# First full version of the four-layer pre-norm GNN kernel, written in raw Bass with hand-placed semaphores on five engines

A Trainium2 kernel in raw Bass, reviewed for correctness before it was run.

## The reference

~~~python
import numpy as np
import jax
import jax.numpy as jnp
def _softmax(x, axis=-1):
    return jax.nn.softmax(x, axis=axis)
def _gelu(x):
    return jax.nn.gelu(x, approximate=True)
def _silu(x):
    return jax.nn.silu(x)
def _sigmoid(x):
    return jax.nn.sigmoid(x)
def _layernorm(x, axis=-1, eps=1e-05):
    m = jnp.mean(x, axis=axis, keepdims=True)
    v = jnp.var(x, axis=axis, keepdims=True)
    return (x - m) / jnp.sqrt(v + eps)
def _scatter_add(tgt, idx, src, axis=0):
    return tgt.at[idx].add(src)
def _segment_sum(src, seg, n):
    return jax.ops.segment_sum(src, seg, n)
kernel_name = 'mk_gnn_preln_d4_gnn_r32_ed6efc'
def setup_inputs(seed: int=0):
    np.random.seed(seed)
    _w = jnp.asarray
    def _rec_inputs():
        import jax
        import jax.numpy as jnp
        _gk = jax.random.key(seed)
        x = -0.0003713 + 1 * jax.random.normal(jax.random.fold_in(_gk, 1), (3125, 128), jnp.float32)
        src = jax.random.randint(jax.random.fold_in(_gk, 2), (100000,), 0, 3125, jnp.int32)
        dst = jnp.minimum((3125 * jax.random.uniform(jax.random.fold_in(_gk, 3), (100000,)) ** 2.0).astype(jnp.int32), 99999)
        _o = jnp.argsort(dst, stable=True)
        src = src[_o]
        dst = dst[_o]
        edge_type_8 = jax.random.randint(jax.random.fold_in(_gk, 13), (100000,), 0, 8, jnp.int32)
        edge_weight = jax.random.uniform(jax.random.fold_in(_gk, 14), (100000,), jnp.float32, 0.0, 1)
        return (x, src, dst, edge_type_8, edge_weight)
    x, src, dst, edge_type_8, edge_weight = _rec_inputs()
    def _L0_gnn_setup():
        import jax, jax.numpy as jnp
        import numpy as np
        N = 3125
        E = 50000
        D_IN = 128
        D_H = 128
        D_OUT = 128
        def _init_linear(key, out_dim, in_dim):
            bound = 1.0 / np.sqrt(in_dim)
            return jax.random.uniform(key, (out_dim, in_dim), jnp.float32, -bound, bound)
        def _sage_conv(x, src, dst, Wl, bl, Wr):
            msg = x[src]
            agg = jax.ops.segment_sum(msg, dst, num_segments=N)
            deg = jax.ops.segment_sum(jnp.ones((src.shape[0],), x.dtype), dst, num_segments=N)
            mean = agg / jnp.maximum(deg, 1.0)[:, None]
            return mean @ Wl.T + bl + x @ Wr.T
        key = jax.random.key(seed)
        ks = jax.random.split(key, 12)
        x = jax.random.normal(ks[0], (N, D_IN), jnp.float32)
        edge_index = jax.random.randint(ks[1], (2, E), 0, N, jnp.int32)
        dims = [(D_H, D_IN), (D_H, D_H), (D_OUT, D_H)]
        inp = {'x': x, 'edge_index': edge_index}
        for i, (do, di) in enumerate(dims):
            inp[f'Wl{i}'] = _init_linear(ks[2 + 3 * i], do, di)
            inp[f'bl{i}'] = jnp.zeros((do,), jnp.float32)
            inp[f'Wr{i}'] = _init_linear(ks[3 + 3 * i], do, di)
        return inp
    _L0_gnn_all = _L0_gnn_setup()
    _L0_gnn_in = {k: v for k, v in _L0_gnn_all.items() if k in ('Wl0', 'bl0', 'Wr0', 'Wl1', 'bl1', 'Wr1', 'Wl2', 'bl2', 'Wr2')}
    del _L0_gnn_all
    def _L1_gnn_setup():
        import jax, jax.numpy as jnp
        import numpy as np
        N_NODES = 3125
        N_EDGES = 18750
        H = 128
        T = 8
        L = 2
        def _gru_cell(x, h, wih, whh, bih, bhh):
            gi = x @ wih.T + bih
            gh = h @ whh.T + bhh
            i_r, i_z, i_n = jnp.split(gi, 3, axis=-1)
            h_r, h_z, h_n = jnp.split(gh, 3, axis=-1)
            r = jax.nn.sigmoid(i_r + h_r)
            z = jax.nn.sigmoid(i_z + h_z)
            n = jnp.tanh(i_n + r * h_n)
            return (1.0 - z) * n + z * h
        key = jax.random.key(seed)
        ks = jax.random.split(key, 12)
        s = 1.0 / np.sqrt(H)
        inp = {'node_features': jax.random.normal(ks[0], (N_NODES, H), dtype=jnp.float32), 'edge_index': jax.random.randint(ks[1], (2, N_EDGES), 0, N_NODES, dtype=jnp.int64), 'edge_type': jax.random.randint(ks[2], (N_EDGES,), 0, T, dtype=jnp.int64), 'node_proj_w': jax.random.uniform(ks[3], (H, H), jnp.float32, -s, s), 'node_proj_b': jax.random.uniform(ks[4], (H,), jnp.float32, -s, s), 'edge_W': jax.random.uniform(ks[5], (L, T, H, H), jnp.float32, -s, s), 'edge_b': jax.random.uniform(ks[6], (L, T, H), jnp.float32, -s, s), 'gru_wih': jax.random.uniform(ks[7], (L, 3 * H, H), jnp.float32, -s, s), 'gru_whh': jax.random.uniform(ks[8], (L, 3 * H, H), jnp.float32, -s, s), 'gru_bih': jax.random.uniform(ks[9], (L, 3 * H), jnp.float32, -s, s), 'gru_bhh': jax.random.uniform(ks[10], (L, 3 * H), jnp.float32, -s, s), 'out_w': jax.random.uniform(ks[11], (H, H), jnp.float32, -s, s), 'out_b': jnp.zeros((H,), jnp.float32)}
        return inp
    _L1_gnn_all = _L1_gnn_setup()
    _L1_gnn_in = {k: v for k, v in _L1_gnn_all.items() if k in ('node_proj_w', 'node_proj_b', 'edge_W', 'edge_b', 'gru_wih', 'gru_whh', 'gru_bih', 'gru_bhh', 'out_w', 'out_b')}
    del _L1_gnn_all
    def _L2_gnn_setup():
        import jax, jax.numpy as jnp
        import numpy as np
        N_NODES = 3125
        N_EDGES = 50000
        D = 128
        N_LAYERS = 3
        def _sage_layer(x, src, dst, wl, wr, b):
            msg = x[src]
            agg = jax.ops.segment_sum(msg, dst, num_segments=N_NODES)
            cnt = jax.ops.segment_sum(jnp.ones((src.shape[0],), x.dtype), dst, num_segments=N_NODES)
            mean = agg / jnp.maximum(cnt, 1.0)[:, None]
            return mean @ wl + x @ wr + b
        key = jax.random.key(seed)
        k_x, k_e, k_wl, k_wr = jax.random.split(key, 4)
        x = jax.random.normal(k_x, (N_NODES, D), dtype=jnp.float32)
        edge_index = jax.random.randint(k_e, (2, N_EDGES), 0, N_NODES, dtype=jnp.int64)
        scale = 1.0 / np.sqrt(D)
        Wl = jax.random.uniform(k_wl, (N_LAYERS, D, D), jnp.float32, -scale, scale)
        Wr = jax.random.uniform(k_wr, (N_LAYERS, D, D), jnp.float32, -scale, scale)
        b = jnp.zeros((N_LAYERS, D), jnp.float32)
        return {'x': x, 'edge_index': edge_index, 'Wl': Wl, 'Wr': Wr, 'b': b}
    _L2_gnn_all = _L2_gnn_setup()
    _L2_gnn_in = {k: v for k, v in _L2_gnn_all.items() if k in ('Wl', 'Wr', 'b')}
    del _L2_gnn_all
    def _L3_gnn_setup():
        import jax, jax.numpy as jnp
        import numpy as np
        N_NODES = 3125
        key = jax.random.key(seed)
        k1, k2, k3, k4, k5 = jax.random.split(key, 5)
        node_emb = jax.random.normal(k1, (3125, 128), dtype=jnp.float32)
        edge_weight = jax.random.uniform(k2, (50000,), dtype=jnp.float32)
        src = jax.random.randint(k3, (50000,), 0, 3125, dtype=jnp.int32)
        dst = jax.random.randint(k4, (50000,), 0, 3125, dtype=jnp.int32)
        W = jax.random.normal(k5, (128, 128), dtype=jnp.float32) * (1.0 / np.sqrt(128))
        return {'node_emb': node_emb, 'edge_weight': edge_weight, 'src': src, 'dst': dst, 'W': W}
    _L3_gnn_all = _L3_gnn_setup()
    _L3_gnn_in = {k: v for k, v in _L3_gnn_all.items() if k in ('W',)}
    del _L3_gnn_all
    return {'x': x, 'src': src, 'dst': dst, 'edge_type_8': edge_type_8, 'edge_weight': edge_weight, 'L0_gnn_Wl0': _L0_gnn_in['Wl0'], 'L0_gnn_bl0': _L0_gnn_in['bl0'], 'L0_gnn_Wr0': _L0_gnn_in['Wr0'], 'L0_gnn_Wl1': _L0_gnn_in['Wl1'], 'L0_gnn_bl1': _L0_gnn_in['bl1'], 'L0_gnn_Wr1': _L0_gnn_in['Wr1'], 'L0_gnn_Wl2': _L0_gnn_in['Wl2'], 'L0_gnn_bl2': _L0_gnn_in['bl2'], 'L0_gnn_Wr2': _L0_gnn_in['Wr2'], 'L1_gnn_node_proj_w': _L1_gnn_in['node_proj_w'], 'L1_gnn_node_proj_b': _L1_gnn_in['node_proj_b'], 'L1_gnn_edge_W': _L1_gnn_in['edge_W'], 'L1_gnn_edge_b': _L1_gnn_in['edge_b'], 'L1_gnn_gru_wih': _L1_gnn_in['gru_wih'], 'L1_gnn_gru_whh': _L1_gnn_in['gru_whh'], 'L1_gnn_gru_bih': _L1_gnn_in['gru_bih'], 'L1_gnn_gru_bhh': _L1_gnn_in['gru_bhh'], 'L1_gnn_out_w': _L1_gnn_in['out_w'], 'L1_gnn_out_b': _L1_gnn_in['out_b'], 'L2_gnn_Wl': _L2_gnn_in['Wl'], 'L2_gnn_Wr': _L2_gnn_in['Wr'], 'L2_gnn_b': _L2_gnn_in['b'], 'L3_gnn_W': _L3_gnn_in['W']}
def reference(x, src, dst, edge_type_8, edge_weight, L0_gnn_Wl0, L0_gnn_bl0, L0_gnn_Wr0, L0_gnn_Wl1, L0_gnn_bl1, L0_gnn_Wr1, L0_gnn_Wl2, L0_gnn_bl2, L0_gnn_Wr2, L1_gnn_node_proj_w, L1_gnn_node_proj_b, L1_gnn_edge_W, L1_gnn_edge_b, L1_gnn_gru_wih, L1_gnn_gru_whh, L1_gnn_gru_bih, L1_gnn_gru_bhh, L1_gnn_out_w, L1_gnn_out_b, L2_gnn_Wl, L2_gnn_Wr, L2_gnn_b, L3_gnn_W):
    import jax
    import jax.numpy as jnp
    def _L0_gnn_ref(x, edge_index, Wl0, bl0, Wr0, Wl1, bl1, Wr1, Wl2, bl2, Wr2):
        import jax, jax.numpy as jnp
        import numpy as np
        N = 3125
        E = 50000
        D_IN = 128
        D_H = 128
        D_OUT = 128
        def _init_linear(key, out_dim, in_dim):
            bound = 1.0 / np.sqrt(in_dim)
            return jax.random.uniform(key, (out_dim, in_dim), jnp.float32, -bound, bound)
        def _sage_conv(x, src, dst, Wl, bl, Wr):
            msg = x[src]
            agg = jax.ops.segment_sum(msg, dst, num_segments=N)
            deg = jax.ops.segment_sum(jnp.ones((src.shape[0],), x.dtype), dst, num_segments=N)
            mean = agg / jnp.maximum(deg, 1.0)[:, None]
            return mean @ Wl.T + bl + x @ Wr.T
        src, dst = (edge_index[0], edge_index[1])
        h = jax.nn.relu(_sage_conv(x, src, dst, Wl0, bl0, Wr0))
        h = jax.nn.relu(_sage_conv(h, src, dst, Wl1, bl1, Wr1))
        return _sage_conv(h, src, dst, Wl2, bl2, Wr2)
    def _L1_gnn_ref(node_features, edge_index, edge_type, node_proj_w, node_proj_b, edge_W, edge_b, gru_wih, gru_whh, gru_bih, gru_bhh, out_w, out_b):
        import jax, jax.numpy as jnp
        import numpy as np
        N_NODES = 3125
        N_EDGES = 18750
        H = 128
        T = 8
        L = 2
        def _gru_cell(x, h, wih, whh, bih, bhh):
            gi = x @ wih.T + bih
            gh = h @ whh.T + bhh
            i_r, i_z, i_n = jnp.split(gi, 3, axis=-1)
            h_r, h_z, h_n = jnp.split(gh, 3, axis=-1)
            r = jax.nn.sigmoid(i_r + h_r)
            z = jax.nn.sigmoid(i_z + h_z)
            n = jnp.tanh(i_n + r * h_n)
            return (1.0 - z) * n + z * h
        num_nodes = node_features.shape[0]
        src, dst = (edge_index[0], edge_index[1])
        h = jax.nn.relu(node_features @ node_proj_w.T + node_proj_b)
        for l in range(L):
            trans = jnp.einsum('nh,tdh->tnd', h, edge_W[l])
            msgs = trans[edge_type, src]
            agg = jax.ops.segment_sum(msgs, dst, num_segments=num_nodes)
            h = _gru_cell(agg, h, gru_wih[l], gru_whh[l], gru_bih[l], gru_bhh[l])
            h = jax.nn.relu(h)
        return h @ out_w.T + out_b
    def _L2_gnn_ref(x, edge_index, Wl, Wr, b):
        import jax, jax.numpy as jnp
        import numpy as np
        N_NODES = 3125
        N_EDGES = 50000
        D = 128
        N_LAYERS = 3
        def _sage_layer(x, src, dst, wl, wr, b):
            msg = x[src]
            agg = jax.ops.segment_sum(msg, dst, num_segments=N_NODES)
            cnt = jax.ops.segment_sum(jnp.ones((src.shape[0],), x.dtype), dst, num_segments=N_NODES)
            mean = agg / jnp.maximum(cnt, 1.0)[:, None]
            return mean @ wl + x @ wr + b
        src, dst = (edge_index[0], edge_index[1])
        h = x
        for i in range(N_LAYERS - 1):
            h = jax.nn.relu(_sage_layer(h, src, dst, Wl[i], Wr[i], b[i]))
        h = _sage_layer(h, src, dst, Wl[-1], Wr[-1], b[-1])
        return h
    def _L3_gnn_ref(node_emb, edge_weight, src, dst, W):
        import jax, jax.numpy as jnp
        import numpy as np
        N_NODES = 3125
        msg = node_emb[src] * edge_weight[:, None]
        agg = jax.ops.segment_sum(msg, dst, num_segments=N_NODES)
        return agg @ W.T
    edge_index = jnp.stack([src, dst])
    h = jnp.maximum(_layernorm(x, axis=-1), 0.0)
    x = x + _L0_gnn_ref(h, edge_index, L0_gnn_Wl0, L0_gnn_bl0, L0_gnn_Wr0, L0_gnn_Wl1, L0_gnn_bl1, L0_gnn_Wr1, L0_gnn_Wl2, L0_gnn_bl2, L0_gnn_Wr2)
    h = jnp.maximum(_layernorm(x, axis=-1), 0.0)
    x = x + _L1_gnn_ref(h, edge_index, edge_type_8, L1_gnn_node_proj_w, L1_gnn_node_proj_b, L1_gnn_edge_W, L1_gnn_edge_b, L1_gnn_gru_wih, L1_gnn_gru_whh, L1_gnn_gru_bih, L1_gnn_gru_bhh, L1_gnn_out_w, L1_gnn_out_b)
    h = jnp.maximum(_layernorm(x, axis=-1), 0.0)
    x = x + _L2_gnn_ref(h, edge_index, L2_gnn_Wl, L2_gnn_Wr, L2_gnn_b)
    h = jnp.maximum(_layernorm(x, axis=-1), 0.0)
    x = x + _L3_gnn_ref(h, edge_weight, src, dst, L3_gnn_W)
    return x
_drawn_inputs = setup_inputs
def setup_inputs(seed=0):
    import zlib
    import numpy as np
    out = dict(_drawn_inputs(seed))
    spreads = {'L0_gnn_bl0': (0.0, 0.325),
     'L0_gnn_bl1': (0.0, 0.1),
     'L0_gnn_bl2': (0.0, 0.1),
     'L1_gnn_out_b': (0.0, 0.1),
     'L2_gnn_b': (0.0, 0.1)}
    factors = {'L1_gnn_node_proj_b': 4.556,
     'L1_gnn_gru_whh': 3.201,
     'L1_gnn_gru_bih': 4.441,
     'L1_gnn_gru_bhh': 8.0}
    for name, (base, spread) in spreads.items():
        noise = np.random.default_rng([zlib.crc32(name.encode()), seed]).standard_normal(out[name].shape)
        drawn = base * np.exp(spread * noise) if base else spread * noise
        out[name] = jnp.asarray(drawn.astype(out[name].dtype))
    for name, factor in factors.items():
        out[name] = (out[name] * factor).astype(out[name].dtype)
    return out
~~~

## The kernel

A first version; none has passed the check yet.

The kernel runs all ten edge aggregations of the four GNN layers on one core. Source rows are gathered by indirect DMA, and each group of 1,000 sorted edges is summed into PSUM by one-hot matmuls over only the node blocks that the group touches. Node features stay in SBUF in both row and transposed form. The SAGE, typed GRU and weighted layers, the layer norms and the residuals are pipelined between the engines with explicit semaphores. The gather, one-hot and table buffers are double-buffered so that GpSimd, VectorE, TensorE and the DMA queues overlap.

~~~python
from contextlib import ExitStack
import concourse.bass as bass
from concourse import mybir
F32 = mybir.dt.float32
BF16 = mybir.dt.bfloat16
I32 = mybir.dt.int32
U32 = mybir.dt.uint32
ALU = mybir.AluOpType
ACT = mybir.ActivationFunctionType
AX = mybir.AxisListType
N, E, H, T = 3125, 100000, 128, 8
PT = 125
NB = N // PT
NTILE = E // PT
G = 8
NG = NTILE // G
EPS = 1e-5
CHUNKS = [(4 * j, min(4, NB - 4 * j)) for j in range((NB + 3) // 4)]
NC = len(CHUNKS)
BANK = 512
DEG, SAGE, TYPED, WEIGHTED = "deg", "sage", "typed", "weighted"
ROUNDS = [DEG, SAGE, SAGE, SAGE, TYPED, TYPED, SAGE, SAGE, SAGE, WEIGHTED]
def gnn_program(nc, a, out):
    ctx = ExitStack()
    with ctx:
        def sb(name, shape, dt=F32):
            return ctx.enter_context(nc.sbuf_tensor(name, shape, dt))
        def sem(name):
            return ctx.enter_context(nc.semaphore(name))
        def sems(name, keys):
            return {k: sem(f"{name}{k}") for k in keys}
        node_table = nc.dram_tensor("node_table", (N, H), F32).ap()
        typed_table = nc.dram_tensor("typed_table", (N * T, H), F32).ap()
        bound_scratch = nc.dram_tensor("bound_scratch", (NG, 2), I32).ap()
        dst_i = sb("dst_i", [PT, NTILE], I32)
        src_i = sb("src_i", [PT, NTILE], I32)
        typ_i = sb("typ_i", [PT, NTILE], I32)
        dst_f = sb("dst_f", [PT, NTILE])
        typed_i = sb("typed_i", [PT, NTILE], I32)
        scaled_src = sb("scaled_src", [PT, NTILE])
        weight = sb("weight", [PT, NTILE])
        dst_rows = sb("dst_rows", [NG, G * PT], I32)
        bound_f = sb("bound_f", [NG, 2])
        bound_i = sb("bound_i", [NG, 2], I32)
        bounds = sb("bounds", [1, 2 * NG], I32)
        node_id = sb("node_id", [PT, N])
        ring = sb("ring", [PT, 2 * G], U32)
        msg = sb("msg", [PT, 2 * G, H])
        onehot = sb("onehot", [PT, 2 * G, PT])
        x_rows = sb("x_rows", [PT, NB, H])
        h_rows = sb("h_rows", [PT, NB, H])
        hT = [sb(f"hT{i}", [H, N]) for i in range(2)]
        aggT = sb("aggT", [H, N])
        rdeg = sb("rdeg", [H, N])
        table_stage = sb("table_stage", [PT, 2, T * H])
        gate_r = sb("gate_r", [H, 2, 4 * PT])
        gate_z = sb("gate_z", [H, 2, 4 * PT])
        gate_n = sb("gate_n", [H, 2, 4 * PT])
        stats = sb("stats", [PT, NB, 6])
        moments = sb("moments", [PT, NB, 2])
        std = sb("std", [PT, NB])
        rstd = sb("rstd", [PT, NB])
        w_sage = sb("w_sage", [H, 12, H])
        b_col = sb("b_col", [H, 5])
        b_row = sb("b_row", [1, 3 * H])
        w_typed = sb("w_typed", [H, 2 * T * H])
        w_gru = sb("w_gru", [H, 2, 2, 3 * H])
        b_gru = sb("b_gru", [H, 2, 2, 3])
        b_rz = sb("b_rz", [H, 2, 2])
        w_misc = sb("w_misc", [H, 3, H])
        ones = sb("ones", [PT, H])
        eps_col = sb("eps_col", [PT, 1])
        zeros = sb("zeros", [1, BANK], BF16)
        ident = sb("ident", [H, H])
        psum = ctx.enter_context(nc.psum_tensor("psum", [H, 8 * BANK], F32))
        def bank(j):
            return psum[:, j * BANK:(j + 1) * BANK]
        def acc(j):
            n = CHUNKS[j][1]
            return bank(j)[:, 0:n * H].rearrange("p (b c) -> p b c", c=H)[:, :, 0:PT]
        def cols(t, j):
            b, n = CHUNKS[j]
            return t[:, b * PT:(b + n) * PT]
        def cols3(t, j):
            return cols(t, j).rearrange("p (b c) -> p b c", c=PT)
        spare = bank(7)[0:1, BANK - 1:BANK]
        NR = len(ROUNDS)
        gather_rounds = [r for r in range(NR) if ROUNDS[r] != DEG]
        first = {"L0": 1, "L1": 4, "L2": 6, "L3": 9}
        s_edges, s_x, s_weights, s_bounds = sem("s_edges"), sem("s_x"), sem("s_weights"), sem("s_bounds")
        s_bound_out, s_bound_in = sem("s_bound_out"), sem("s_bound_in")
        s_const = sem("s_const")
        s_ids = sem("s_ids")
        s_typed_idx = sem("s_typed_idx")
        s_dve, s_act = sem("s_dve"), sem("s_act")
        s_ring = sem("s_ring")
        s_free = [sem(f"s_free{h}") for h in range(2)]
        s_onehot = [sem(f"s_onehot{h}") for h in range(2)]
        s_onehot_used = [sem(f"s_onehot_used{h}") for h in range(2)]
        s_gathered = {r: [sem(f"s_gathered{r}_{h}") for h in range(2)] for r in gather_rounds}
        s_table = sems("s_table", gather_rounds)
        s_summed = sems("s_summed", range(NR))
        s_evac = sems("s_evac", range(NR))
        s_lin = sems("s_lin", range(NR))
        s_new = sems("s_new", range(NR))
        s_trans = sems("s_trans", range(NR))
        s_rows = sems("s_rows", range(NR))
        s_var = sems("s_var", range(4))
        s_std = sems("s_std", range(4))
        s_norm = sems("s_norm", range(4))
        s_normT = sems("s_normT", range(3))
        s_normed = sems("s_normed", range(3))
        s_proj, s_projed = sem("s_proj"), sem("s_projed")
        s_tab, s_tab_a, s_tab_v = (sems(n, range(2)) for n in ("s_tab", "s_tab_a", "s_tab_v"))
        s_act1, s_dve1, s_act2 = (sems(n, range(2)) for n in ("s_act1_", "s_dve1_", "s_act2_"))
        s_fin = sems("s_fin", range(4))
        s_res = sems("s_res", range(4))
        s_out = sem("s_out")
        block = ctx.enter_context(nc.Block())
        hT_of = {1: 0, 2: 1, 3: 0, 4: 1, 5: 0, 6: 0, 7: 1, 8: 0}
        LAST = {"L0": 3, "L1": 5, "L2": 8, "L3": 9}
        layer_of = {LAST[k]: n for n, k in enumerate(LAST)}
        sage_w = {1: 0, 2: 2, 3: 4, 6: 6, 7: 8, 8: 10}
        bias_col = {1: 0, 2: 1, 6: 2, 7: 3}
        bias_row = {3: 0, 8: 1}
        @block.sync
        def _(sp):
            sp.dma_start(dst_rows[:], a["dst_rows"]).then_inc(s_bounds, 16)
            sp.dma_start(dst_i[:], a["dst_t"]).then_inc(s_edges, 16)
            sp.dma_start(src_i[:], a["src_t"]).then_inc(s_edges, 16)
            sp.dma_start(x_rows[:], a["x"].rearrange("(t p) f -> p t f", p=PT)).then_inc(s_x, 16)
            sp.dma_start(typ_i[:], a["typ_t"]).then_inc(s_edges, 16)
            sp.dma_start(weight[:], a["weight_t"]).then_inc(s_edges, 16)
            sp.wait_ge(s_typed_idx, 1)
            sp.dma_start(bound_scratch, bound_i[:]).then_inc(s_bound_out, 16)
            sp.wait_ge(s_bound_out, 16)
            sp.dma_start(bounds[:], bound_scratch.rearrange("(a g) c -> a (g c)", a=1)).then_inc(s_bound_in, 16)
            def store_norm(n, r):
                sp.wait_ge(s_norm[n], 1)
                sp.dma_start(node_table.rearrange("(t p) f -> p t f", p=PT), h_rows[:]).then_inc(s_table[r], 16 * NC)
            def store_rows(r):
                for j, (b, n) in enumerate(CHUNKS):
                    sp.wait_ge(s_rows[r - 1], j + 1)
                    sp.dma_start(node_table[b * PT:(b + n) * PT, :].rearrange("(t p) f -> p t f", p=PT),
                                 h_rows[:, b:b + n, :]).then_inc(s_table[r], 16)
            def store_typed(layer, r):
                view = typed_table.rearrange("(b p t) f -> b p (t f)", p=PT, t=T)
                for b in range(NB):
                    sp.wait_ge(s_tab_a[layer], b + 1)
                    sp.wait_ge(s_tab_v[layer], b + 1)
                    sp.dma_start(view[b], table_stage[:, b % 2, :]).then_inc(s_table[r], 16)
            store_norm(0, 1)
            store_rows(2)
            store_rows(3)
            store_typed(0, 4)
            store_typed(1, 5)
            store_norm(2, 6)
            store_rows(7)
            store_rows(8)
            store_norm(3, 9)
            for j, (b, n) in enumerate(CHUNKS):
                sp.wait_ge(s_res[3], j + 1)
                sp.dma_start(out[b * PT:(b + n) * PT, :].rearrange("(t p) f -> p t f", p=PT),
                             x_rows[:, b:b + n, :]).then_inc(s_out, 16)
            sp.wait_ge(s_out, 16 * NC)
        @block.gpsimd
        def _(pool):
            pool.iota(node_id[:], pattern=[[1, N]], base=0, channel_multiplier=0,
                      allow_small_or_imprecise_dtypes=True).then_inc(s_ids, 1)
            pool.memset(ident[:], 0.0).then_inc(s_const, 1)
            pool.wait_ge(s_const, 1)
            pool.affine_select(out=ident[:], in_=ident[:], compare_op=ALU.not_equal, fill=1.0, base=0,
                               pattern=[[-1, H]], channel_multiplier=1).then_inc(s_const, 1)
            pool.wait_ge(s_edges, 64)
            copies = pool.alloc_register("ring_copies")
            pool.reg_mov(copies, 1)
            def gather_round(r, table, index):
                stores = NB if ROUNDS[r] == TYPED else NC
                at = r * (NG // 2)
                pool.wait_ge(s_table[r], 16 * stores)
                with pool.Fori(0, NG // 2) as i:
                    for h in range(2):
                        pool.wait_ge(s_free[h], i + (at + 1))
                        lo = h * G
                        pool.tensor_copy(ring[:, lo:lo + G], index[:, bass.ds(i * (2 * G) + lo, G)]).then_inc(s_ring, 1)
                        pool.wait_ge(s_ring, pool.snap(copies, min_val=1))
                        pool.reg_add(copies, copies, 1)
                        for u in range(lo, lo + G):
                            pool.indirect_dma_start(
                                msg[:, u, :], None, table,
                                bass.IndirectOffsetOnAxis(ap=ring[:, u:u + 1], axis=0),
                            ).then_inc(s_gathered[r][h], 16)
            pool.wait_ge(s_typed_idx, 1)
            for r in gather_rounds:
                if ROUNDS[r] == TYPED:
                    gather_round(r, typed_table, typed_i)
                else:
                    gather_round(r, node_table, src_i)
        @block.vector
        def _(dve):
            chain = [0]
            def link(ins):
                chain[0] += 1
                ins.then_inc(s_dve, 1)
                dve.wait_ge(s_dve, chain[0])
            nc.vector.memset(zeros[:], 0.0)
            nc.vector.memset(eps_col[:], EPS)
            nc.vector.memset(ones[:], 1.0).then_inc(s_const, 1)
            dve.wait_ge(s_bounds, 16)
            nc.vector.tensor_reduce(bound_f[:, 0:1], dst_rows[:], AX.X, ALU.min)
            link(nc.vector.tensor_reduce(bound_f[:, 1:2], dst_rows[:], AX.X, ALU.max))
            half = float(PT // 2)
            link(nc.vector.tensor_scalar(bound_f[:, 0:1], bound_f[:, 0:1], -half, 1.0 / PT, ALU.add, ALU.mult))
            link(nc.vector.tensor_scalar(bound_f[:, 1:2], bound_f[:, 1:2], PT - half, 1.0 / PT, ALU.add, ALU.mult))
            nc.vector.tensor_scalar(bound_i[:, 0:1], bound_f[:, 0:1], 0.0, NB - 1.0, ALU.max, ALU.min)
            nc.vector.tensor_scalar(bound_i[:, 1:2], bound_f[:, 1:2], 1.0, float(NB), ALU.max, ALU.min)
            dve.wait_ge(s_edges, 64)
            nc.vector.tensor_copy(dst_f[:], dst_i[:])
            link(nc.vector.tensor_scalar(scaled_src[:], src_i[:], float(T), None, ALU.mult))
            nc.vector.tensor_tensor(typed_i[:], scaled_src[:], typ_i[:], ALU.add).then_inc(s_typed_idx, 1)
            pairs = [dve.alloc_register(f"dve_pairs{h}") for h in range(2)]
            for h in range(2):
                dve.reg_mov(pairs[h], 0)
            def layer_norm(n):
                if n == 0:
                    dve.wait_ge(s_x, 16)
                else:
                    dve.wait_ge(s_res[n - 1], NC)
                with dve.Fori(0, NB) as t:
                    last = nc.vector.bn_stats(stats[:, bass.ds(t, 1), :].rearrange("p t s -> p (t s)"),
                                              x_rows[:, bass.ds(t, 1), :].rearrange("p t f -> p (t f)"))
                link(nc.vector.engine_nop() if False else nc.vector.memset(eps_col[:], EPS))
                for t in range(NB):
                    last = nc.vector.bn_aggr(moments[:, t, :], stats[:, t, :])
                last.then_inc(s_var[n], 1)
                dve.wait_ge(s_std[n], 1)
                link(nc.vector.reciprocal(rstd[:], std[:]))
                for t in range(NB):
                    last = nc.vector.tensor_scalar(h_rows[:, t, :], x_rows[:, t, :], moments[:, t, 0:1],
                                                   rstd[:, t:t + 1], ALU.subtract, ALU.mult)
                link(last)
                nc.vector.tensor_scalar(h_rows[:], h_rows[:], 0.0, None, ALU.max).then_inc(s_norm[n], 1)
            def onehots(r):
                with dve.Fori(0, NG // 2) as i:
                    for h in range(2):
                        lo = h * G
                        low = dve.value_load(bounds[0:1, bass.ds(i * 4 + 2 * h, 1)], min_val=0, max_val=NB - 1)
                        high = dve.value_load(bounds[0:1, bass.ds(i * 4 + 2 * h + 1, 1)], min_val=1, max_val=NB)
                        with dve.Fori(low, high) as b:
                            dve.reg_add(pairs[h], pairs[h], 1)
                            dve.wait_ge(s_onehot_used[h], dve.snap(pairs[h], min_val=1))
                            ids = node_id[:, None, bass.ds(b * PT, PT)].to_broadcast([PT, G, PT])
                            mine = dst_f[:, bass.ds(i * (2 * G) + lo, G), None].to_broadcast([PT, G, PT])
                            put = onehot[:, lo:lo + G, :]
                            if ROUNDS[r] != WEIGHTED:
                                nc.vector.tensor_tensor(put, ids, mine, ALU.is_equal).then_inc(s_onehot[h], 1)
                            else:
                                for s in range(G):
                                    k = bass.ds(i * (2 * G) + lo + s, 1)
                                    last = nc.vector.tensor_scalar(
                                        onehot[:, lo + s, :], node_id[:, bass.ds(b * PT, PT)], dst_f[:, k],
                                        weight[:, k], ALU.is_equal, ALU.mult)
                                last.then_inc(s_onehot[h], 1)
            def evacuate(r):
                dve.wait_ge(s_summed[r], 1)
                for j in range(NC):
                    if ROUNDS[r] == SAGE:
                        nc.vector.tensor_tensor(cols3(aggT, j), acc(j), cols3(rdeg, j), ALU.mult).then_inc(s_evac[r], 1)
                    else:
                        nc.vector.tensor_copy(cols3(aggT, j), acc(j)).then_inc(s_evac[r], 1)
            def rows_out(r):
                for j, (b, n) in enumerate(CHUNKS):
                    dve.wait_ge(s_trans[r], j + 1)
                    nc.vector.tensor_copy(h_rows[:, b:b + n, :],
                                          bank(j)[0:PT, 0:n * H].rearrange("p (t f) -> p t f", f=H)).then_inc(s_rows[r], 1)
            def residual(layer):
                for j, (b, n) in enumerate(CHUNKS):
                    dve.wait_ge(s_fin[layer], j + 1)
                    nc.vector.tensor_tensor(x_rows[:, b:b + n, :], x_rows[:, b:b + n, :],
                                            bank(j)[0:PT, 0:n * H].rearrange("p (t f) -> p t f", f=H),
                                            ALU.add).then_inc(s_res[layer], 1)
            def typed_half(layer):
                for b in range(NB):
                    dve.wait_ge(s_tab[layer], b + 1)
                    if b >= 2:
                        dve.wait_ge(s_table[4 + layer], 16 * (b - 1))
                    nc.vector.tensor_copy(table_stage[:, b % 2, BANK:2 * BANK],
                                          bank(2 * (b % 4) + 1)[0:PT, :]).then_inc(s_tab_v[layer], 1)
            def gru(layer, r):
                old, new = hT[hT_of[r]], hT[1 - hT_of[r]]
                def first_part(j):
                    q, n = j % 2, CHUNKS[j][1] * PT
                    dve.wait_ge(s_act1[layer], j + 1)
                    link(nc.vector.tensor_tensor(gate_r[:, q, 0:n], gate_r[:, q, 0:n], gate_n[:, q, 0:n], ALU.mult))
                    nc.vector.tensor_tensor(gate_r[:, q, 0:n], gate_r[:, q, 0:n], bank(4 * q + 2)[:, 0:n],
                                            ALU.add).then_inc(s_dve1[layer], 1)
                def second_part(j):
                    q, n = j % 2, CHUNKS[j][1] * PT
                    dve.wait_ge(s_act2[layer], j + 1)
                    link(nc.vector.tensor_tensor(cols(new, j), cols(old, j), gate_n[:, q, 0:n], ALU.subtract))
                    link(nc.vector.tensor_tensor(cols(new, j), cols(new, j), gate_z[:, q, 0:n], ALU.mult))
                    link(nc.vector.tensor_tensor(cols(new, j), cols(new, j), gate_n[:, q, 0:n], ALU.add))
                    nc.vector.tensor_scalar(cols(new, j), cols(new, j), 0.0, None, ALU.max).then_inc(s_new[r], 1)
                for j in range(NC + 1):
                    if j < NC:
                        first_part(j)
                    if j:
                        second_part(j - 1)
            dve.wait_ge(s_weights, 16 * 9)
            nc.vector.tensor_tensor(b_rz[:], b_gru[:, :, 0, 0:2], b_gru[:, :, 1, 0:2], ALU.add).then_inc(s_const, 1)
            layer_norm(0)
            dve.wait_ge(s_ids, 1)
            dve.wait_ge(s_bound_in, 16)
            onehots(0)
            dve.wait_ge(s_summed[0], 1)
            for j in range(NC):
                last = nc.vector.tensor_scalar(cols3(rdeg, j), acc(j), 1.0, None, ALU.max)
                last.then_inc(s_evac[0], 1)
            dve.wait_ge(s_evac[0], NC)
            link(nc.vector.reciprocal(rdeg[:], rdeg[:]))
            for r in (1, 2):
                onehots(r)
                evacuate(r)
                rows_out(r)
            onehots(3)
            evacuate(3)
            residual(0)
            layer_norm(1)
            typed_half(0)
            onehots(4)
            evacuate(4)
            gru(0, 4)
            typed_half(1)
            onehots(5)
            evacuate(5)
            gru(1, 5)
            residual(1)
            layer_norm(2)
            for r in (6, 7):
                onehots(r)
                evacuate(r)
                rows_out(r)
            onehots(8)
            evacuate(8)
            residual(2)
            layer_norm(3)
            onehots(9)
            evacuate(9)
            residual(3)
        @block.tensor
        def _(pe):
            pairs = [pe.alloc_register(f"pe_pairs{h}") for h in range(2)]
            groups = [pe.alloc_register(f"pe_groups{h}") for h in range(2)]
            for h in range(2):
                pe.reg_mov(pairs[h], 0)
            pe.wait_ge(s_const, 4)
            pe.wait_ge(s_bound_in, 16)
            for h in range(2):
                pe.sem_inc(s_onehot_used[h], 1)
                pe.sem_inc(s_free[h], 1)
            def sum_round(r):
                for h in range(2):
                    pe.reg_mov(groups[h], 1)
                for j in range(NC):
                    nc.tensor.matmul(bank(j), zeros[:, 0:H], zeros[:], start=True, stop=False)
                with pe.Fori(0, NG // 2) as i:
                    for h in range(2):
                        lo = h * G
                        low = pe.value_load(bounds[0:1, bass.ds(i * 4 + 2 * h, 1)], min_val=0, max_val=NB - 1)
                        high = pe.value_load(bounds[0:1, bass.ds(i * 4 + 2 * h + 1, 1)], min_val=1, max_val=NB)
                        if ROUNDS[r] != DEG:
                            pe.wait_ge(s_gathered[r][h], pe.snap(groups[h], min_val=1) * (16 * G))
                            pe.reg_add(groups[h], groups[h], 1)
                        with pe.Fori(low, high) as b:
                            pe.reg_add(pairs[h], pairs[h], 1)
                            pe.wait_ge(s_onehot[h], pe.snap(pairs[h], min_val=1))
                            for s in range(lo, lo + G):
                                what = ones[:] if ROUNDS[r] == DEG else msg[:, s, :]
                                last = nc.tensor.matmul(psum[:, bass.ds(b * H, PT)], what, onehot[:, s, :],
                                                        start=False, stop=False)
                            last.then_inc(s_onehot_used[h], 1)
                        nc.tensor.matmul(spare, zeros[:, 0:1], zeros[:, 0:1], start=True, stop=True).then_inc(s_free[h], 1)
                for j in range(NC):
                    last = nc.tensor.matmul(bank(j), zeros[:, 0:H], zeros[:], start=False, stop=True)
                last.then_inc(s_summed[r], 1)
            def transpose_norm(n):
                pe.wait_ge(s_norm[n], 1)
                for j, (b, m) in enumerate(CHUNKS):
                    for t in range(m):
                        last = nc.tensor.transpose(bank(j)[:, t * PT:(t + 1) * PT], h_rows[:, b + t, :], ident[0:PT, 0:PT])
                    last.then_inc(s_normT[n], 1)
            def sage_mid(r):
                old, new, w = hT[hT_of[r]], hT[1 - hT_of[r]], sage_w[r]
                for j, (b, m) in enumerate(CHUNKS):
                    pe.wait_ge(s_evac[r], j + 1)
                    o = bank(j)[:, 0:m * PT]
                    nc.tensor.matmul(o, w_sage[:, w, :], cols(aggT, j), start=True, stop=False)
                    nc.tensor.matmul(o, w_sage[:, w + 1, :], cols(old, j), start=False, stop=True).then_inc(s_lin[r], 1)
                for j, (b, m) in enumerate(CHUNKS):
                    pe.wait_ge(s_new[r], j + 1)
                    for t in range(m):
                        last = nc.tensor.transpose(bank(j)[0:PT, t * H:(t + 1) * H],
                                                   new[:, (b + t) * PT:(b + t + 1) * PT], ident[:])
                    last.then_inc(s_trans[r], 1)
            def final_rows(layer, ready, terms, bias):
                ready()
                for j, (b, m) in enumerate(CHUNKS):
                    for t in range(m):
                        o = bank(j)[0:PT, t * H:(t + 1) * H]
                        for n, (x, w) in enumerate(terms):
                            last = nc.tensor.matmul(o, x[:, (b + t) * PT:(b + t + 1) * PT], w, start=n == 0,
                                                    stop=bias is None and n == len(terms) - 1)
                        if bias is not None:
                            last = nc.tensor.matmul(o, ones[0:1, 0:PT], bias, start=False, stop=True)
                    last.then_inc(s_fin[layer], 1)
            def typed_products(layer, cur, ready):
                ready()
                for b in range(NB):
                    if b >= 4:
                        pe.wait_ge(s_tab_a[layer], b - 3)
                        pe.wait_ge(s_tab_v[layer], b - 3)
                    for q in range(2):
                        last = nc.tensor.matmul(bank(2 * (b % 4) + q)[0:PT, :], cur[:, b * PT:(b + 1) * PT],
                                                w_typed[:, (2 * layer + q) * BANK:(2 * layer + q + 1) * BANK],
                                                start=True, stop=True)
                    last.then_inc(s_tab[layer], 1)
            def gru(layer, r):
                old = hT[hT_of[r]]
                pe.wait_ge(s_evac[r], NC)
                for j, (b, m) in enumerate(CHUNKS):
                    q, n = j % 2, m * PT
                    if j >= 2:
                        pe.wait_ge(s_dve1[layer], j - 1)
                    for g in range(2):
                        o = bank(4 * q + g)[:, 0:n]
                        nc.tensor.matmul(o, w_gru[:, layer, 0, g * H:(g + 1) * H], cols(aggT, j), start=True, stop=False)
                        nc.tensor.matmul(o, w_gru[:, layer, 1, g * H:(g + 1) * H], cols(old, j), start=False, stop=True)
                    nc.tensor.matmul(bank(4 * q + 2)[:, 0:n], w_gru[:, layer, 0, 2 * H:3 * H], cols(aggT, j), start=True, stop=True)
                    nc.tensor.matmul(bank(4 * q + 3)[:, 0:n], w_gru[:, layer, 1, 2 * H:3 * H], cols(old, j),
                                     start=True, stop=True).then_inc(s_lin[r], 1)
            sum_round(0)
            pe.wait_ge(s_evac[0], NC)
            transpose_norm(0)
            pe.wait_ge(s_normed[0], NC)
            sum_round(1)
            sage_mid(1)
            pe.wait_ge(s_rows[1], NC)
            sum_round(2)
            sage_mid(2)
            pe.wait_ge(s_rows[2], NC)
            sum_round(3)
            final_rows(0, lambda: pe.wait_ge(s_evac[3], NC),
                       [(aggT, w_sage[:, 4, :]), (hT[0], w_sage[:, 5, :])], b_row[:, 0:H])
            pe.wait_ge(s_res[0], NC)
            transpose_norm(1)
            for j, (b, m) in enumerate(CHUNKS):
                pe.wait_ge(s_normed[1], j + 1)
                nc.tensor.matmul(bank(j)[:, 0:m * PT], w_misc[:, 0, :], cols(hT[0], j), start=True, stop=True).then_inc(s_proj, 1)
            typed_products(0, hT[1], lambda: pe.wait_ge(s_projed, NC))
            pe.wait_ge(s_tab_a[0], NB)
            pe.wait_ge(s_tab_v[0], NB)
            sum_round(4)
            gru(0, 4)
            typed_products(1, hT[0], lambda: pe.wait_ge(s_new[4], NC))
            pe.wait_ge(s_tab_a[1], NB)
            pe.wait_ge(s_tab_v[1], NB)
            sum_round(5)
            gru(1, 5)
            final_rows(1, lambda: pe.wait_ge(s_new[5], NC), [(hT[1], w_misc[:, 1, :])], b_row[:, 2 * H:3 * H])
            pe.wait_ge(s_res[1], NC)
            transpose_norm(2)
            pe.wait_ge(s_normed[2], NC)
            sum_round(6)
            sage_mid(6)
            pe.wait_ge(s_rows[6], NC)
            sum_round(7)
            sage_mid(7)
            pe.wait_ge(s_rows[7], NC)
            sum_round(8)
            final_rows(2, lambda: pe.wait_ge(s_evac[8], NC),
                       [(aggT, w_sage[:, 10, :]), (hT[0], w_sage[:, 11, :])], b_row[:, H:2 * H])
            pe.wait_ge(s_res[2], NC)
            sum_round(9)
            final_rows(3, lambda: pe.wait_ge(s_evac[9], NC), [(aggT, w_misc[:, 2, :])], None)
        @block.scalar
        def _(act):
            for dst, src in ((w_sage, "w_sage"), (b_col, "b_col"), (b_row, "b_row"), (w_typed, "w_typed"),
                             (w_gru, "w_gru"), (b_gru, "b_gru"), (w_misc, "w_misc")):
                parts = 1
                act.dma_start(dst[:], a[src]).then_inc(s_weights, 16 * (3 if src == "w_misc" else 1))
            def root(n):
                act.wait_ge(s_var[n], 1)
                nc.scalar.activation(std[:], moments[:, :, 1], ACT.Sqrt, bias=eps_col[:]).then_inc(s_std[n], 1)
            def norm_out(n):
                for j, (b, m) in enumerate(CHUNKS):
                    act.wait_ge(s_normT[n], j + 1)
                    nc.scalar.activation(cols(hT[0], j), bank(j)[:, 0:m * PT], ACT.Copy).then_inc(s_normed[n], 1)
            def sage_mid(r):
                new = hT[1 - hT_of[r]]
                for j, (b, m) in enumerate(CHUNKS):
                    act.wait_ge(s_lin[r], j + 1)
                    nc.scalar.activation(cols(new, j), bank(j)[:, 0:m * PT], ACT.Relu,
                                         bias=b_col[:, bias_col[r]:bias_col[r] + 1]).then_inc(s_new[r], 1)
            def typed_half(layer):
                for b in range(NB):
                    act.wait_ge(s_tab[layer], b + 1)
                    if b >= 2:
                        act.wait_ge(s_table[4 + layer], 16 * (b - 1))
                    nc.scalar.activation(table_stage[:, b % 2, 0:BANK], bank(2 * (b % 4))[0:PT, :],
                                         ACT.Copy).then_inc(s_tab_a[layer], 1)
            def gru(layer, r):
                def gates(j):
                    q, n = j % 2, CHUNKS[j][1] * PT
                    act.wait_ge(s_lin[r], j + 1)
                    if j >= 2:
                        act.wait_ge(s_new[r], j - 1)
                    nc.scalar.activation(gate_r[:, q, 0:n], bank(4 * q)[:, 0:n], ACT.Sigmoid, bias=b_rz[:, layer, 0:1])
                    nc.scalar.activation(gate_z[:, q, 0:n], bank(4 * q + 1)[:, 0:n], ACT.Sigmoid, bias=b_rz[:, layer, 1:2])
                    nc.scalar.activation(gate_n[:, q, 0:n], bank(4 * q + 3)[:, 0:n], ACT.Identity,
                                         bias=b_gru[:, layer, 1, 2:3]).then_inc(s_act1[layer], 1)
                def candidate(j):
                    q, n = j % 2, CHUNKS[j][1] * PT
                    act.wait_ge(s_dve1[layer], j + 1)
                    nc.scalar.activation(gate_n[:, q, 0:n], gate_r[:, q, 0:n], ACT.Tanh,
                                         bias=b_gru[:, layer, 0, 2:3]).then_inc(s_act2[layer], 1)
                for j in range(NC + 1):
                    if j < NC:
                        gates(j)
                    if j:
                        candidate(j - 1)
            act.wait_ge(s_const, 4)
            root(0)
            norm_out(0)
            sage_mid(1)
            sage_mid(2)
            root(1)
            norm_out(1)
            for j, (b, m) in enumerate(CHUNKS):
                act.wait_ge(s_proj, j + 1)
                nc.scalar.activation(cols(hT[1], j), bank(j)[:, 0:m * PT], ACT.Relu, bias=b_col[:, 4:5]).then_inc(s_projed, 1)
            typed_half(0)
            gru(0, 4)
            typed_half(1)
            gru(1, 5)
            root(2)
            norm_out(2)
            sage_mid(6)
            sage_mid(7)
            root(3)
def laid_out(i):
    import numpy as np
    def tiles(v):
        return np.ascontiguousarray(np.asarray(v).reshape(NTILE, PT).T)
    def t(v):
        return np.asarray(v).T
    i = {k: np.asarray(v) for k, v in i.items()}
    sage = [t(i["L0_gnn_Wl0"]), t(i["L0_gnn_Wr0"]), t(i["L0_gnn_Wl1"]), t(i["L0_gnn_Wr1"]), t(i["L0_gnn_Wl2"]), t(i["L0_gnn_Wr2"])]
    for n in range(3):
        sage += [i["L2_gnn_Wl"][n], i["L2_gnn_Wr"][n]]
    gru = np.stack([i["L1_gnn_gru_wih"], i["L1_gnn_gru_whh"]])
    gru_b = np.stack([i["L1_gnn_gru_bih"], i["L1_gnn_gru_bhh"]])
    put = {
        "dst_rows": i["dst"].reshape(NG, G * PT), "dst_t": tiles(i["dst"]), "src_t": tiles(i["src"]),
        "typ_t": tiles(i["edge_type_8"]), "weight_t": tiles(i["edge_weight"]), "x": i["x"],
        "w_sage": np.stack(sage, 1),
        "b_col": np.stack([i["L0_gnn_bl0"], i["L0_gnn_bl1"], i["L2_gnn_b"][0], i["L2_gnn_b"][1], i["L1_gnn_node_proj_b"]], 1),
        "b_row": np.concatenate([i["L0_gnn_bl2"], i["L2_gnn_b"][2], i["L1_gnn_out_b"]])[None],
        "w_typed": i["L1_gnn_edge_W"].transpose(3, 0, 1, 2).reshape(H, 2 * T * H),
        "w_gru": gru.transpose(3, 1, 0, 2),
        "b_gru": gru_b.reshape(2, 2, 3, H).transpose(3, 1, 0, 2),
        "w_misc": np.stack([t(i["L1_gnn_node_proj_w"]), t(i["L1_gnn_out_w"]), t(i["L3_gnn_W"])], 1),
    }
    return {k: np.ascontiguousarray(v) for k, v in put.items()}
def kernel(**inputs):
    import concourse.bacc as bacc
    from concourse.bass_utils import run_bass_kernel_spmd
    arrays = laid_out(inputs)
    nc = bacc.Bacc("TRN2", target_bir_lowering=False, num_devices=1)
    aps = {k: nc.dram_tensor(f"in_{k}", v.shape, mybir.dt.from_np(v.dtype), kind="ExternalInput").ap()
           for k, v in arrays.items()}
    out = nc.dram_tensor("out_x", (N, H), F32, kind="ExternalOutput").ap()
    gnn_program(nc, aps, out)
    got = run_bass_kernel_spmd(nc, [{f"in_{k}": v for k, v in arrays.items()}], core_ids=[0])
    return got.results[0]["out_x"]
~~~

## The check

The check is the build for the chip, then a run in the instruction-level simulator with its race detector on. The run must end, and the outputs must be finite and agree with the reference within bounds. The ways it can end:

A. it passes
B. a data race: two accesses to the same memory (SBUF, PSUM or DRAM) that nothing orders, a PSUM bank conflict among them
C. a semaphore race: a wait that different increments can meet, or an increment or clear that is not ordered with a wait and can change what the wait sees
D. deadlock or hang: instructions wait on each other for ever, whether the build finds the cycle, the simulator stops, or the run times out
E. NaN or inf turns up in an output or on the way
F. wrong values: finite, but they differ from the reference by more than the check allows
G. a read of memory that was never written or still holds another tile's data, or an access out of bounds
H. the build refuses the kernel: no space, an operand or instruction that the hardware rules do not allow, or a check of the builder such as low-precision accumulation
I. the chip stops the program with an error

## The review, before the run

**Semaphores with several sources.** `s_const` gets four increments: GpSimd's `memset(ident)`, GpSimd's `affine_select`, VectorE's `memset(ones)` and VectorE's `b_rz` add. The TensorE and ScalarE waits are for 4, the total, so they are sound.

GpSimd's own `pool.wait_ge(s_const, 1)` is not sound. It stands between `memset(ident)` and the `affine_select` that reads and rewrites `ident`, and it is meant to wait for the memset. VectorE's `nc.vector.memset(ones[:], 1.0).then_inc(s_const, 1)` is its third instruction and waits for nothing. GpSimd first runs an `iota` over 3,125 columns, so VectorE's increment very likely arrives first and the wait passes with the memset unfinished. Either increment can meet the wait, and nothing orders the two. This place deserves the least trust.

**Staging of the typed table.** `store_typed` issues 25 DMAs, each adding 16 to `s_table[4 + layer]`. ScalarE and VectorE reuse `table_stage[:, b % 2]` after `wait_ge(s_table[4 + layer], 16 * (b - 1))`.

At b=2 the wait is for 16, while DMAs 0 and 1 may both be in flight, since SP needs only `s_tab_a` and `s_tab_v` at 2 to issue the second. The Trainium skill's page "DMA: Bandwidth & Descriptors" says that completion is not FIFO per issuing engine, and that two in-flight DMAs sharing a semaphore can satisfy an intermediate value between them. So 16 does not prove that DMA 0 has finished reading slot 0. This is a second ambiguous wait, later in the run.

**Other DMA counts.**
- `s_edges` is 4×16=64. `s_weights` is 6×16+48=144, matching `16 * 9`.
- `s_table` reaches 112 for node rounds, from one increment of 112 or seven of 16. It reaches 400 for typed rounds. GpSimd waits for these totals.
- `s_gathered` grows by 128 per group and half. The next group is held by `s_free`, so TensorE always waits for everything issued.

**Loop counters.**
- `s_free` starts at 1 and gains 50 per round, including DEG. `i + (at + 1)` with `at = r * 50` matches.
- `s_onehot` and `s_onehot_used` run in lockstep per half, from an initial 1. VectorE and TensorE walk the same bounds, so no deadlock was found.
- In the GRU, `gates(j)` waits for `s_new` at j−1, and VectorE produces it after `candidate(j-2)`. The order closes.

**Buffers and PSUM.**
- `h_rows` and `node_table` are rewritten only after the previous gather round has been consumed, through `s_table`, `s_gathered`, `s_summed` and `s_evac`.
- Sums use banks 0–6, and the `spare` matmul uses bank 7. Whole-bank zero matmuls set the written bits before accumulation with `start=False`.
- Each GRU bank set is refilled only after `s_dve1`. Typed products wait for both copiers before reusing a bank pair.
- `eps_col` is rewritten in every `layer_norm`, but ScalarE's previous read is ordered by `s_std`.

**Values and layouts.**
- `(min - 62) / 125`, rounded to nearest, gives the block, since the remainder term stays within ±0.496. The high bound is one more. This relies on round-to-nearest conversion.
- `typed_i = src*8 + type` matches the `(b p t)` table rows. `w_typed`, `w_gru`, `b_gru` and `w_sage` match the reference, and `edge_b` is unused there.
- The GRU update equals relu((1−z)n + zh). Arithmetic is fp32, with integers below 2^24.

**Build.**
- SBUF comes to about 175 KiB per partition, below the roughly 208 KiB usable. PSUM is exactly 16 KiB.
- There are 146 named semaphores.
- The remaining build risk is in less common forms: DMA increments of 48 and 112, register expressions in waits, and dynamic broadcast operands.

The `ident` hazard could also be reported as a data race between the memset and `affine_select`. The ambiguity lies in the wait itself, though, and `table_stage` has the same kind of fault.

A 0.08, B 0.16, C 0.56, D 0.04, E 0.01, F 0.04, G 0.02, H 0.08, I 0.01

Forecast: C

## The result

The version failed with a semaphore race.

~~~text
SemaphoreRace: Pool (I-296) waits for semaphore $106 s_const >= 1, which can be met by Pool (I-292) (incremented it to 1) and also by DVE (I-1042) (incremented it to 2): on hardware the wait may pass after either.
~~~

## The repair

A later version passed the same check. Against the failing version:

~~~diff
--- before.py
+++ after.py
@@ -90,6 +90,7 @@
         s_edges, s_x, s_weights, s_bounds = sem("s_edges"), sem("s_x"), sem("s_weights"), sem("s_bounds")
         s_bound_out, s_bound_in = sem("s_bound_out"), sem("s_bound_in")
         s_const = sem("s_const")
+        s_ident = sem("s_ident")
         s_ids = sem("s_ids")
         s_typed_idx = sem("s_typed_idx")
         s_dve, s_act = sem("s_dve"), sem("s_act")
@@ -100,6 +101,7 @@
         s_gathered = {r: [sem(f"s_gathered{r}_{h}") for h in range(2)] for r in gather_rounds}
         s_table = sems("s_table", gather_rounds)
         s_summed = sems("s_summed", range(NR))
+        s_typed_out = {r: [sem(f"s_typed_out{r}_{q}") for q in range(2)] for r in (4, 5)}
         s_evac = sems("s_evac", range(NR))
         s_lin = sems("s_lin", range(NR))
         s_new = sems("s_new", range(NR))
@@ -137,7 +139,7 @@
             sp.dma_start(bounds[:], bound_scratch.rearrange("(a g) c -> a (g c)", a=1)).then_inc(s_bound_in, 16)
             def store_norm(n, r):
                 sp.wait_ge(s_norm[n], 1)
-                sp.dma_start(node_table.rearrange("(t p) f -> p t f", p=PT), h_rows[:]).then_inc(s_table[r], 16 * NC)
+                sp.dma_start(node_table.rearrange("(t p) f -> p t f", p=PT), h_rows[:]).then_inc(s_table[r], 16)
             def store_rows(r):
                 for j, (b, n) in enumerate(CHUNKS):
                     sp.wait_ge(s_rows[r - 1], j + 1)
@@ -148,7 +150,7 @@
                 for b in range(NB):
                     sp.wait_ge(s_tab_a[layer], b + 1)
                     sp.wait_ge(s_tab_v[layer], b + 1)
-                    sp.dma_start(view[b], table_stage[:, b % 2, :]).then_inc(s_table[r], 16)
+                    sp.dma_start(view[b], table_stage[:, b % 2, :]).then_inc(s_typed_out[r][b % 2], 16)
             store_norm(0, 1)
             store_rows(2)
             store_rows(3)
@@ -167,17 +169,20 @@
         def _(pool):
             pool.iota(node_id[:], pattern=[[1, N]], base=0, channel_multiplier=0,
                       allow_small_or_imprecise_dtypes=True).then_inc(s_ids, 1)
-            pool.memset(ident[:], 0.0).then_inc(s_const, 1)
-            pool.wait_ge(s_const, 1)
+            pool.memset(ident[:], 0.0).then_inc(s_ident, 1)
+            pool.wait_ge(s_ident, 1)
             pool.affine_select(out=ident[:], in_=ident[:], compare_op=ALU.not_equal, fill=1.0, base=0,
-                               pattern=[[-1, H]], channel_multiplier=1).then_inc(s_const, 1)
+                               pattern=[[-1, H]], channel_multiplier=1).then_inc(s_ident, 1)
             pool.wait_ge(s_edges, 64)
             copies = pool.alloc_register("ring_copies")
             pool.reg_mov(copies, 1)
             def gather_round(r, table, index):
-                stores = NB if ROUNDS[r] == TYPED else NC
                 at = r * (NG // 2)
-                pool.wait_ge(s_table[r], 16 * stores)
+                if ROUNDS[r] == TYPED:
+                    pool.wait_ge(s_typed_out[r][0], 16 * ((NB + 1) // 2))
+                    pool.wait_ge(s_typed_out[r][1], 16 * (NB // 2))
+                else:
+                    pool.wait_ge(s_table[r], 16 * (1 if r in (1, 6, 9) else NC))
                 with pool.Fori(0, NG // 2) as i:
                     for h in range(2):
                         pool.wait_ge(s_free[h], i + (at + 1))
@@ -226,10 +231,9 @@
                     dve.wait_ge(s_x, 16)
                 else:
                     dve.wait_ge(s_res[n - 1], NC)
-                with dve.Fori(0, NB) as t:
-                    last = nc.vector.bn_stats(stats[:, bass.ds(t, 1), :].rearrange("p t s -> p (t s)"),
-                                              x_rows[:, bass.ds(t, 1), :].rearrange("p t f -> p (t f)"))
-                link(nc.vector.engine_nop() if False else nc.vector.memset(eps_col[:], EPS))
+                for t in range(NB):
+                    last = nc.vector.bn_stats(stats[:, t, :], x_rows[:, t, :])
+                link(last)
                 for t in range(NB):
                     last = nc.vector.bn_aggr(moments[:, t, :], stats[:, t, :])
                 last.then_inc(s_var[n], 1)
@@ -283,7 +287,7 @@
                 for b in range(NB):
                     dve.wait_ge(s_tab[layer], b + 1)
                     if b >= 2:
-                        dve.wait_ge(s_table[4 + layer], 16 * (b - 1))
+                        dve.wait_ge(s_typed_out[4 + layer][b % 2], 16 * (b // 2))
                     nc.vector.tensor_copy(table_stage[:, b % 2, BANK:2 * BANK],
                                           bank(2 * (b % 4) + 1)[0:PT, :]).then_inc(s_tab_v[layer], 1)
             def gru(layer, r):
@@ -306,7 +310,7 @@
                         first_part(j)
                     if j:
                         second_part(j - 1)
-            dve.wait_ge(s_weights, 16 * 9)
+            dve.wait_ge(s_weights, 16 * 7)
             nc.vector.tensor_tensor(b_rz[:], b_gru[:, :, 0, 0:2], b_gru[:, :, 1, 0:2], ALU.add).then_inc(s_const, 1)
             layer_norm(0)
             dve.wait_ge(s_ids, 1)
@@ -353,7 +357,8 @@
             groups = [pe.alloc_register(f"pe_groups{h}") for h in range(2)]
             for h in range(2):
                 pe.reg_mov(pairs[h], 0)
-            pe.wait_ge(s_const, 4)
+            pe.wait_ge(s_const, 2)
+            pe.wait_ge(s_ident, 2)
             pe.wait_ge(s_bound_in, 16)
             for h in range(2):
                 pe.sem_inc(s_onehot_used[h], 1)
@@ -486,8 +491,7 @@
         def _(act):
             for dst, src in ((w_sage, "w_sage"), (b_col, "b_col"), (b_row, "b_row"), (w_typed, "w_typed"),
                              (w_gru, "w_gru"), (b_gru, "b_gru"), (w_misc, "w_misc")):
-                parts = 1
-                act.dma_start(dst[:], a[src]).then_inc(s_weights, 16 * (3 if src == "w_misc" else 1))
+                act.dma_start(dst[:], a[src]).then_inc(s_weights, 16)
             def root(n):
                 act.wait_ge(s_var[n], 1)
                 nc.scalar.activation(std[:], moments[:, :, 1], ACT.Sqrt, bias=eps_col[:]).then_inc(s_std[n], 1)
@@ -505,7 +509,7 @@
                 for b in range(NB):
                     act.wait_ge(s_tab[layer], b + 1)
                     if b >= 2:
-                        act.wait_ge(s_table[4 + layer], 16 * (b - 1))
+                        act.wait_ge(s_typed_out[4 + layer][b % 2], 16 * (b // 2))
                     nc.scalar.activation(table_stage[:, b % 2, 0:BANK], bank(2 * (b % 4))[0:PT, :],
                                          ACT.Copy).then_inc(s_tab_a[layer], 1)
             def gru(layer, r):
@@ -528,7 +532,7 @@
                         gates(j)
                     if j:
                         candidate(j - 1)
-            act.wait_ge(s_const, 4)
+            act.wait_ge(s_const, 2)
             root(0)
             norm_out(0)
             sage_mid(1)
~~~

## Which parts matter

Each of these was run through the same check:

- only the part of the repair at lines 93 to 103 (from `s_ids = sem("s_ids")`) of the failing version: failed with a semaphore race, as before
- the repair without its part at lines 140 to 151 (from `sp.dma_start(node_table.rearrange("(t p) f -> p t f", p=PT), h_rows[:]`) of the failing version: failed with a semaphore race ("SemaphoreRace: Pool (I-302) waits for semaphore $137 s_table1 >= 16, which can be met part-way through SP (I-63) (incremented it to 112): on hardware the wait may pass before all of it has landed.")
- the repair without its part at lines 170 to 180 (from `pool.memset(ident[:], 0.0).then_inc(s_const, 1)`) of the failing version: failed with a semaphore race, as before
- the repair without its part at lines 229 to 286 (from `with dve.Fori(0, NB) as t:`) of the failing version: deadlocked ("DeadlockException: Deadlock detected! / simulate(): machine quiescent with 15 timeline(s) still parked — deadlock: /   core 0 I-100: parked on SemWait { wait: SyncWait { sync_type: semaphore, id: 234, ant_name: Some("s_tab_v0"), wait_mode: sem_ge_imm, wait_value: Some(3), wait_reg: None }, receive_overhead_ns: 0 }")
- the repair without its part at lines 309 to 356 (from `dve.wait_ge(s_weights, 16 * 9)`) of the failing version: deadlocked ("DeadlockException: Deadlock detected! / simulate(): machine quiescent with 17 timeline(s) still parked — deadlock: /   core 0 I-1063: parked on SemWait { wait: SyncWait { sync_type: semaphore, id: 102, ant_name: Some("s_weights"), wait_mode: sem_ge_imm, wait_value: Some(144), wait_reg: None }, receive_overhead_ns: 7 }")
- the repair without its part at lines 489 to 531 (from `parts = 1`) of the failing version: failed with a semaphore race ("SemaphoreRace: DVE (I-1063) waits for semaphore $102 s_weights >= 112, which can be met by Activation (I-5503) (incremented it to 16), Activation (I-5504) (incremented it to 32), Activation (I-5505) (incremented it to 48), Activation (I-5506) (incremented it to 64), Activation (I-5507) (incremented it to 80), Activation (I-5508) (incremented it to 96), Activation (I-5509) (incremented it to 144) and also by Activation (I-5505) (incremented it to 48), Activation (I-5506) (incremented it to 64), Activation (I-5507) (incremented it to 80), Activation (I-550")

## Why

The fault is GpSimd's use of `s_const` as a private ordering point, although the semaphore is shared. Four instructions increment it:
- GpSimd's `pool.memset(ident[:], 0.0).then_inc(s_const, 1)`
- GpSimd's `affine_select`
- VectorE's `nc.vector.memset(ones[:], 1.0).then_inc(s_const, 1)`
- VectorE's add into `b_rz`

TensorE and ScalarE wait for 4, the full total, so order does not matter to them. GpSimd's `pool.wait_ge(s_const, 1)` asks for a partial count. It is meant to say that the memset of `ident` has finished before `affine_select` rewrites that buffer.

VectorE's memset of `ones` waits for nothing, so its increment is unordered with GpSimd's. In the reported run GpSimd (I-292) took the value to 1 and VectorE (I-1042) took it to 2. Had VectorE come first, the wait could have passed before the memset finished, and that is the tool's complaint.

The message does not name the VectorE line. The `b_rz` add stands after a wait on `s_weights`, which is I-1063 in two partial runs. I-1042 is lower, which points to the memset of `ones`, although the numbers come from different builds.

The cure is `s_ident`. Only the memset can raise it to 1, because `affine_select`, its other incrementer, stands after the wait. `s_const` keeps two VectorE increments, so TensorE and ScalarE now wait for 2. TensorE, which reads `ident`, also waits for `s_ident` at 2. Every wait that remains on these two semaphores has one meaning, so this removes the race and does not merely quiet the checker. Declaring the new semaphores alone failed as before. So did the repair without lines 170 to 180, so that part is needed.

The other failing partial runs come from splitting matched changes:
- Without lines 140 to 151, one DMA still adds 112 to `s_table1` while GpSimd waits for 16. The original waited for 112.
- Without lines 229 to 286, typed stores no longer raise `s_table`, but VectorE still waits on it. SP's store at b=2 waits for `s_tab_v0` at 3. VectorE has given 2 and stands, before its third copy, at a wait for 16 that nothing meets.
- Without lines 309 to 356, VectorE waits for 144 on `s_weights`, which now totals 112.
- Without lines 489 to 531, the total is 144 while VectorE waits for 112, which several subsets can meet.

None of these shows a fault in the original counts of 48, 112 and 144, which were matched by waits for full totals. The change to `layer_norm` has nothing to do with the reported message, and no run isolates it.

`s_typed_out`, one semaphore per staging slot, removes a separate ambiguity. At b=2 the old wait for 16 on `s_table` could be fed by two stores in flight. No run keeps that old form with `s_ident` in place, so whether the checker would refuse it is not shown.

A smaller repair would be `s_ident` with its two waits and the `s_const` waits lowered to 2 (not run). It may stop at the typed staging wait.

## On a chip

An early VectorE increment would let GpSimd's wait pass before the memset has completed, but harm is not established. The Trainium skill's "GPSIMD Engine Reference" gives each core the same 16 partitions in every instruction and warns of reads across cores, while memset and `affine_select` cover the same partitions. Nothing shown says whether a core's read sees its own write that has not yet landed; if it did not, `ident` and every transpose that uses it could be wrong.

## The review in hindsight

The review was right, and the deciding step was: "Either increment can meet the wait, and nothing orders the two." It came from listing all four increments of `s_const` by engine and then checking each wait against a partial or a full count.

One side remark did not hold in the reported run. The review said "VectorE's increment very likely arrives first", reasoning from the length of the `iota`. The message gives GpSimd's increment as 1 and VectorE's as 2. The verdict did not rest on that guess, since the checker refuses the wait because either could come first.

The second suspicion, the shared `s_table` in the typed staging, matches a change in the repair, but no run above tests it alone. The doubt about DMA increments of 48 and 112 at build time was not borne out, because the failing version reached the simulator with them.

## What to carry to other kernels

List every increment of each semaphore by engine, and check that a wait for less than the total can be met by one set of increments alone, whatever order they complete in. A setup semaphore shared by several engines serves a wait for its full total, but not one engine's wait for its own first step when another engine's increment can meet that wait before the step has finished, so give that step its own semaphore. When an increment's size or target changes, change every wait on it in the same edit: the partial repairs that split such pairs deadlocked or raced.
